# A change to a kernel

A Trainium2 kernel in raw Bass for eight cores. Each change is traced through the code before it is run; then its result is given, and at the end why.

## The inputs

From the reference program:

~~~python
kernel_name = 'mk_adaln_d1_jaxref_1024_5a232f'
~~~

The reference program's inputs, by name, type and shape, before any split over the cores:

~~~text
L0_attn_x: float32 [8, 4096, 1024]
L0_attn_norm1_w: float32 [1024]
L0_attn_norm1_b: float32 [1024]
L0_attn_wq: float32 [1024, 1024]
L0_attn_bq: float32 [1024]
L0_attn_wk: float32 [1024, 1024]
L0_attn_bk: float32 [1024]
L0_attn_wv: float32 [1024, 1024]
L0_attn_bv: float32 [1024]
L0_attn_wg: float32 [1024, 1024]
L0_attn_bg: float32 [1024]
L0_attn_wo: float32 [1024, 1024]
L0_attn_bo: float32 [1024]
L0_attn_gn_w: float32 [1024]
L0_attn_gn_b: float32 [1024]
L0_attn_norm2_w: float32 [1024]
L0_attn_norm2_b: float32 [1024]
L0_attn_w_in: float32 [1024, 5460]
L0_attn_b_in: float32 [5460]
L0_attn_w_out: float32 [2730, 1024]
L0_attn_b_out: float32 [1024]
L0_ffn_gamma1: float32 [1024]
L0_ffn_Wq: float32 [1024, 1024]
L0_ffn_bq: float32 [1024]
L0_ffn_Wdown: float32 [1024, 64]
L0_ffn_bdown: float32 [64]
L0_ffn_Wup: float32 [64, 2048]
L0_ffn_bup: float32 [2048]
L0_ffn_Wo: float32 [1024, 1024]
L0_ffn_bo: float32 [1024]
L0_ffn_gamma2: float32 [1024]
L0_ffn_Wg: float32 [1024, 8]
L0_ffn_bg: float32 [8]
L0_ffn_We: float32 [8, 1024, 1024]
L0_c: float32 [8, 1024]
L0_wmod: float32 [1024, 6144]
~~~

## The kernel

This version passes the check below. Parts that the changes do not touch are left out, as marked.

~~~python
import contextlib
import numpy as np
import concourse.bass as bass
import concourse.mybir as mybir
from concourse.bass_utils import run_bass_kernel_spmd
F32 = mybir.dt.float32
BF16 = mybir.dt.bfloat16
AF = mybir.ActivationFunctionType
ALU = mybir.AluOpType
AXL = mybir.AxisListType
D = 1024
NCH = 8
H = 16
HD = 64
T = 4096
TT = 256
NT = T // TT
CB = 128
NHID = 2730
NPD = 2816
NPC = 22
EPS1 = 1e-5
EPSR = 1e-6
INVD = 1.0 / D
def _gamma():
    return 1.0 - 2.0 ** (-5.0 - np.arange(H, dtype=np.float64))
def host_consts():
    gam = _gamma()
    n = np.arange(CB, dtype=np.float64)
    DT = np.zeros((128, H * 128), np.float32)
# ... lines 31 to 34 left out
    GCOLW = np.zeros((128, 1024), np.float32)
# ... lines 36 to 38 left out
    GROW = np.zeros((128, 8 * 128), np.float32)
# ... lines 40 to 42 left out
    GBLK = np.zeros((128, 8), np.float32)
# ... lines 44 to 49 left out
def fmv(v):
    return np.ascontiguousarray(np.asarray(v, np.float32).reshape(-1, 128).T)
# ... lines 52 to 66 left out
    def __init__(self, sems):
        self.sems, self.count = sems, {}
    def on(self, engine):
        self.engine = engine
        return self
    def go(self, ins, name):
        ins.then_inc(self.sems[name], 1)
        self.count[name] = self.count.get(name, 0) + 1
        self.name = name
    def settle(self):
        self.engine.wait_ge(self.sems[self.name], self.count[self.name])
    def __call__(self, ins, name):
        self.go(ins, name)
        self.settle()
def build(nc):
    def din(name, shape, dt=F32):
        return nc.dram_tensor(name, list(shape), dt, kind="ExternalInput").ap()
# ... lines 84 to 95 left out
    FMV = {"w1": NCH, "b1": NCH, "w2": NCH, "b2": NCH, "bq": NCH, "bk": NCH, "bg": NCH, "gnw": NCH,
# ... lines 97 to 101 left out
    ROWS = ("bv", "bo", "b_out")
    row_h = {k: din("row_" + k, [1, D]) for k in ROWS}
    CN = host_consts()
    cons_h = {k: din(k, v.shape) for k, v in CN.items()}
    out_h = nc.dram_tensor("out", [T, D], F32, kind="ExternalOutput").ap()
    def dsc(name, shape, dt=F32):
        return nc.dram_tensor(name, list(shape), dt, kind="Internal").ap()
    xb_s = dsc("xb_s", [T, D])
    x1_s = dsc("x1_s", [T, D])
    xf_s = dsc("xf_s", [T, D])
    MODS = ("sa", "A", "ga", "sb", "B", "gb")
    mod_s = dsc("mod_s", [6, 128, D])
    class Semaphores(dict):
        part = "s"
        def __missing__(self, name):
            self[name] = nc.alloc_semaphore(name=self.part + "_" + name)
            return self[name]
    S = Semaphores()
    dve_turn, act_turn, pool_turn = InTurn(S), InTurn(S), InTurn(S)
    def next_part(name):
        nc.clear_and_free_semaphores(list(S.values()))
        nc.all_engine_barrier()
        S.clear()
        S.part = name
        for turn in (dve_turn, act_turn, pool_turn):
            turn.count.clear()
    big = contextlib.ExitStack()
    def sb(name, shape, dt, stack):
        return stack.enter_context(nc.sbuf_tensor(name, list(shape), dt))
    NSUB = T // 128
    identb = sb("identb", [128, 128], BF16, big)
# ... lines 133 to 140 left out
    pb = [big.enter_context(nc.psum_tensor(f"pb{i}", [128, 512], F32)) for i in range(8)]
    fm = lambda k: fmt[k]
# ... lines 143 to 146 left out
    GCOLW = sb("sb_GCOLW", [128, D], BF16, wst)
    GBLK = sb("GBLK", [128, 8], F32, wst)
# ... lines 149 to 160 left out
    def strip_load(e, s, lo, hi, name):
        if s >= 3:
            e.wait_ge(S["mod_mm"], s - 2)
        e.dma_start(
            out=wstrips[s % 3][:].rearrange("p (c n) -> p c n", n=512)[:, lo:hi, :],
            in_=wmod_h[:, 512 * s:512 * (s + 1)].rearrange("(c p) n -> p c n", p=128)[:, lo:hi, :],
        ).then_inc(S[name + str(s % 3)], 16)
    def s_sync(e):
# ... lines 169 to 175 left out
        for k in FMV:
            e.dma_start(out=fm(k)[:], in_=fmv_h[k]).then_inc(S["small"], 16)
        e.dma_start(out=fbdown[:], in_=fbdown_h).then_inc(S["small"], 16)
        e.dma_start(out=GBLK[:], in_=cons_h["GBLKc"]).then_inc(S["small"], 16)
# ... lines 180 to 185 left out
        e.wait_ge(S["modst"], 16 * 4)
        e.wait_ge(S["small"], 16 * (2 + len(FMV)))
    def s_pool(e):
        for k in ("wq", "wk", "wv", "wg", "wo"):
            e.dma_start(out=wsb[k][:].rearrange("p (c n) -> p c n", n=D),
                        in_=W_h[k].rearrange("(c p) n -> p c n", p=128)).then_inc(S["w_ld"], 16)
        for dst, src in ((DTc, cons_h["DTc"]), (GROWc, cons_h["GROWc"]), (GCOLW, cons_h["GCOLWc"]),
                         (identb, cons_h["identc"])):
            e.dma_start(out=dst[:], in_=src).then_inc(S["w_ld"], 16)
        e.wait_ge(S["w_ld"], 16 * 9)
    def s_act(e):
        do = act_turn.on(e)
        e.wait_ge(S["cvec"], 16)
        do(e.activation(out=siluc[:], in_=c_sb[:], func=AF.Silu), "siluc")
# ... lines 200 to 209 left out
    def s_dve(e):
        do = dve_turn.on(e)
        e.wait_ge(S["siluc"], 1)
        do(e.tensor_copy(out=crep[:].rearrange("p (k m) -> p k m", m=128),
                         in_=siluc[:].unsqueeze(2).broadcast_to([128, 8, 128])), "crep")
# ... lines 215 to 220 left out
        for k, f in (("bv", browf), ("bo", browf), ("b_out", browf2)):
# ... lines 222 to 225 left out
            do(e.tensor_tensor(out=t[lo, :], in0=f[lo, :], in1=brhi[lo, :], op=ALU.subtract), "va")
        e.wait_ge(S["small"], 16 * (2 + len(FMV)))
        do(e.tensor_scalar_mul(out=fm("bq")[:], in0=fm("bq")[:], scalar1=0.125), "va")
        do(e.tensor_scalar_mul(out=fm("f_bq")[:], in0=fm("f_bq")[:], scalar1=0.125), "va")
# ... lines 230 to 238 left out
    def s_pe(e):
        e.wait_ge(S["crep"], 1)
        for s in range(12):
            e.wait_ge(S["stripS" + str(s % 3)], 16 * (s // 3 + 1))
            e.wait_ge(S["stripA" + str(s % 3)], 16 * (s // 3 + 1))
            if s >= 4:
                e.wait_ge(S["modE"], s - 3)
            for k in range(NCH):
                mm = e.matmul(pb[s % 4][:], crep[:, 128 * k:128 * (k + 1)],
                              wstrips[s % 3][:, 512 * k:512 * (k + 1)],
                              start=(k == 0), stop=(k == NCH - 1))
            mm.then_inc(S["mod_mm"], 1)
# ... lines 251 to 260 left out
    NH = 8
    hs = [sb("r_hs%d" % i, [128, D], F32, p1s) for i in range(NH)]
    hrs = [sb("r_hrs%d" % i, [128, D], BF16, p1s) for i in range(4)]
# ... lines 264 to 270 left out
    G = sb("r_G", [128, 512], F32, p1s)
# ... lines 272 to 281 left out
    SLOTS = range(-7, NSUB + 3)
# ... lines 283 to 287 left out
        tau, k = tiled(s)
# ... lines 289 to 298 left out
    def p1_sync(e):
# ... lines 300 to 311 left out
        for i in range(NH):
            e.wait_ge(S["xbst%d" % i], 16 * (NSUB // NH))
    def p1_pe(e):
        ring = []
        def ring_bank(freed):
            g = len(ring)
            if g >= 2:
                e.wait_ge(S[ring[g - 2][0]], ring[g - 2][1])
            ring.append(freed)
            return pb[2 + g % 2]
        def scores(s, half):
            q, k = tv(qf[s // 2 % 2]), tv(kf[s // 2 % 2])
            t0 = 128 * (s % 2)
            e.wait_ge(S["pE"], 28 * (s // 2) + 16)
            if 4 * s + 2 * half:
                e.wait_ge(S["sp"], 4 * s + 2 * half)
            for jj in range(4):
                j = 4 * half + jj
                for hh in range(2):
                    mm = e.matmul(pb[hh][:, 128 * jj:128 * (jj + 1)],
                                  k[64 * hh:64 * (hh + 1), j, t0:t0 + 128],
                                  q[64 * hh:64 * (hh + 1), j, t0:t0 + 128],
                                  start=True, stop=True, tile_position=(64 * hh, 0))
                    if jj == 3:
                        mm.then_inc(S["St"], 1)
# ... lines 337 to 352 left out
        def project_fm(tau, key, base):
            xv = tv(xnT[tau % 2])
            e.wait_ge(S["xTE"], 8 * (tau + 1))
            for j in range(NCH):
                bank = ring_bank(("pE", 28 * tau + base + j + 1))
                for kc in range(NCH):
                    mm = e.matmul(bank[:, 0:TT], wv_[key][:, kc, 128 * j:128 * (j + 1)], xv[:, kc, :],
                                  start=(kc == 0), stop=(kc == NCH - 1))
                mm.then_inc(S["pj"], 1)
        def project_v(tau):
            xv = tv(xnT[tau % 2])
            for i in range(4):
                b, hf = i // 2, i % 2
                bank = ring_bank(("pE", 28 * tau + 16 + i + 1))
                for kc in range(NCH):
                    e.matmul(bank[:, 0:512], xv[:, kc, 128 * b:128 * (b + 1)],
                             wv_["wv"][:, kc, 512 * hf:512 * (hf + 1)], start=(kc == 0), stop=False)
                e.matmul(bank[:, 0:512], sel_rows("bv"), bias_rows("bv", hf),
                         start=False, stop=True).then_inc(S["pj"], 1)
        def key_transposes(s):
            tau, k = tiled(s)
            if tile_ok(tau) and k == 0:
                e.wait_ge(S["xTE"], 8 * tau + 4)
            if s:
                e.wait_ge(S["G"], s)
            for j in range(NCH):
                tr = e.transpose(pb[4][:].bitcast(BF16)[:, 128 * j:128 * (j + 1)],
                                 tv(kf[s // 2 % 2])[:, j, 128 * (s % 2):128 * (s % 2 + 1)], identb[:])
            tr.then_inc(S["kT"], 1)
        def output(n):
            w = wf[:].rearrange("p (c t) -> p c t", t=128)
            e.wait_ge(S["gt"], n + 1)
            for hf in range(2):
                bank = ring_bank(("xb", 2 * n + hf + 1))
                for c in range(NCH):
                    e.matmul(bank[:, 0:512], w[:, c, :], wv_["wo"][:, c, 512 * hf:512 * (hf + 1)],
                             start=(c == 0), stop=False)
                e.matmul(bank[:, 0:512], sel_rows("bo"), bias_rows("bo", hf),
                         start=False, stop=True).then_inc(S["wo"], 1)
        def gate_transposes(n):
            e.wait_ge(S["gn"], 16 * (n + 1))
            if n:
                e.wait_ge(S["gTE"], 8 * n)
            e.wait_ge(S["xTE"], 8 * min((n + 1) // 2 + 2, NT))
            for c in range(NCH):
                tr = e.transpose(pb[5][:].bitcast(BF16)[:, 128 * c:128 * (c + 1)],
                                 gnb[:, 128 * c:128 * (c + 1)], identb[:])
            tr.then_inc(S["gT"], 1)
# ... lines 401 to 449 left out
        do = act_turn.on(e)
        pe_group = {}
        def evict(out, n, func, **kw):
            g = pe_group["n"] = pe_group.get("n", 0) + 1
            e.wait_ge(S["pj"], g)
            bank = pb[2 + ring_of[g - 1] % 2]
            do.go(e.activation(out=out, in_=bank[:, 0:n], func=func, **kw), "pE")
        def normalise(n, h):
            do.go(e.activation(out=gnb[:, 64 * h:64 * (h + 1)],
                               in_=pb[6 + h // 8][:, 64 * (h % 8):64 * (h % 8 + 1)], func=AF.Identity,
                               scale=gst[:, 64 + h:65 + h], bias=gst[:, 80 + h:81 + h]), "gn")
# ... lines 461 to 560 left out
        do = dve_turn.on(e)
        do(e.memset(G[:], 0.0), "va")
        do(e.memset(Gbd[:], 0.0), "zero")
        def masked(s, half):
            for hh in range(2):
                o = 128 * (8 * hh + 4 * half)
                e.wait_ge(S["St"], 4 * s + 2 * half + 2)
                do.go(e.tensor_tensor(out=spt[:, o:o + 512], in0=pb[hh][:], in1=DTc[:, o:o + 512],
                                      op=ALU.mult), "sp")
# ... lines 570 to 689 left out
    def p2_sync(e):
        def load_norm(n):
            if n >= 4:
                e.wait_ge(S["nrm"], n - 3)
            e.dma_start(out=xb2[n % 4][:], in_=xb_s[128 * n:128 * (n + 1), :],
                        ).then_inc(S["xb%d" % (n % 4)], 16)
        def half(dram, h):
            return dram[128 * (h // 2):128 * (h // 2 + 1), 512 * (h % 2):512 * (h % 2 + 1)]
        def load_residual(h):
            if h >= 2:
                e.wait_ge(S["x1"], h - 1)
            e.dma_start(out=xr2[h % 2][:], in_=half(x_h, h)).then_inc(S["xr%d" % (h % 2)], 16)
            if h >= 3:
                e.wait_ge(S["x1st%d" % (h % 3)], 16 * (h // 3))
            e.dma_start(out=xo2[h % 3][:], in_=half(xb_s, h)).then_inc(S["xo%d" % (h % 3)], 16)
# ... lines 705 to 718 left out
        for i in range(3):
            e.wait_ge(S["x1st%d" % i], 16 * len(range(i, 2 * NSUB, 3)))
    def p2_pool(e):
        for i in range(11):
            e.dma_start(out=winv[:, :, 512 * i:512 * (i + 1)],
                        in_=winp_h[:, 512 * i:512 * (i + 1)].rearrange("(c p) n -> p c n", p=128),
                        ).then_inc(S["winp%d" % i], 16)
        e.dma_start(out=woutv, in_=woutp_h.rearrange("(c p) n -> p c n", p=128)).then_inc(S["wout"], 16)
        e.wait_ge(S["wout"], 16)
    def p2_pe(e):
        def norm_transposes(t, fills):
            for f in fills:
                if f == 0:
                    e.wait_ge(S["nrm"], 4 * (t + 1))
                if 4 * t + f >= 2:
                    e.wait_ge(S["xTE"], 2 * (4 * t + f - 1))
                for c in range(2):
                    for i in range(4):
                        tr = e.transpose(
                            pb[4 + f % 2][:].bitcast(BF16)[:, 512 * c + 128 * i:512 * c + 128 * (i + 1)],
                            nr2[i][:, 128 * (2 * f + c):128 * (2 * f + c + 1)], identb[:])
                tr.then_inc(S["xT"], 1)
        def output(t, i):
            n = 4 * t + i
            if i == 0:
                e.wait_ge(S["sv"], NPC * (t + 1))
            if n == 0:
                e.wait_ge(S["wout"], 16)
            for hf in range(2):
                bank = pb[6 + hf]
                if n:
                    e.wait_ge(S["ps"], 2 * (n - 1) + hf + 1)
                for j in range(NPC):
                    e.matmul(bank[:, 0:512], sv3[:, j, 128 * i:128 * (i + 1)],
                             woutv[:, j, 512 * hf:512 * (hf + 1)], start=(j == 0), stop=False)
                e.matmul(bank[:, 0:512], sel_rows("b_out"), bias_rows("b_out", hf),
                         start=False, stop=True).then_inc(S["wo"], 1)
# ... lines 756 to 777 left out
    def p2_act(e):
        do = act_turn.on(e)
        def rstd(t):
            e.wait_ge(S["bn"], 4 * (t + 1))
            if t:
                e.wait_ge(S["nrm"], 4 * t)
            do(e.activation(out=ln2[:], in_=mv2[:].rearrange("p (i k) -> p i k", k=2)[:, :, 1],
                            func=AF.Ln, bias=np.float32(EPS1)), "aa")
            do.go(e.activation(out=rs2[:], in_=ln2[:], func=AF.Exp, scale=np.float32(-0.5)), "rs")
        def norm_out(t):
            if t:
                e.wait_ge(S["uv"], 2 * NPC * t)
            for f in range(4):
                e.wait_ge(S["xT"], 4 * t + f + 1)
                for c in range(2):
                    ch = 2 * f + c
                    do.go(e.activation(out=xt2v[:, ch, :],
                                       in_=pb[4 + f % 2][:].bitcast(BF16)[:, 512 * c:512 * (c + 1)],
                                       func=AF.Identity, scale=fm("w2")[:, ch:ch + 1],
                                       bias=fm("b2")[:, ch:ch + 1]), "xTE")
        rstd(0)
        norm_out(0)
        for t in range(NT2):
            for j in range(NPC):
# ... lines 802 to 805 left out
                do.go(e.activation(out=su2[m % 2][:], in_=pb[2 * (j % 2)][:, 0:TT2], func=AF.Silu,
                                   bias=fm("cuv")[:, 2 * j:2 * j + 1]), "su")
                if j == 11 and t + 1 < NT2:
                    rstd(t + 1)
            if t + 1 < NT2:
                norm_out(t + 1)
    def p2_dve(e):
        do = dve_turn.on(e)
        def stats(n):
            i = n % 4
            e.wait_ge(S["xb%d" % i], 16 * (n // 4 + 1))
            if n >= 4:
                e.wait_ge(S["rs"], n // 4)
            for hf in range(2):
                do(e.bn_stats(out=bst2[:, 6 * hf:6 * (hf + 1)],
                              in_=xb2[i][:, 512 * hf:512 * (hf + 1)]), "va")
            do(e.bn_aggr(out=mv2[:, 2 * i:2 * i + 2], in_=bst2[:]), "bn")
        def normalise(n):
            i = n % 4
            e.wait_ge(S["rs"], n // 4 + 1)
            if n >= 4:
                e.wait_ge(S["xT"], 4 * (n // 4))
            do.go(e.tensor_scalar(out=nr2[i][:], in0=xb2[i][:], scalar1=mv2[:, 2 * i:2 * i + 1],
                                  scalar2=rs2[:, i:i + 1], op0=ALU.subtract, op1=ALU.mult), "nrm")
# ... lines 830 to 833 left out
        for t in range(NT2):
            if t:
                e.wait_ge(S["wo"], 8 * t)
            for j in range(NPC):
# ... lines 838 to 840 left out
                do.go(e.scalar_tensor_tensor(out=sv3[:, j, :], in0=pb[2 * (j % 2) + 1][:, 0:TT2],
                                             scalar=fm("cuv")[:, 2 * j + 1:2 * j + 2],
                                             in1=su2[m % 2][:], op0=ALU.add, op1=ALU.mult), "sv")
                if t + 1 < NT2 and j in (2, 4, 6, 8):
                    stats(4 * (t + 1) + j // 2 - 1)
                if t + 1 < NT2 and j in (14, 16, 18, 20):
                    normalise(4 * (t + 1) + j // 2 - 7)
            for h in range(8 * t, 8 * t + 8):
# ... lines 849 to 852 left out
                e.wait_ge(S["wo"], h + 1)
                do(e.tensor_tensor(out=o, in0=pb[6 + h % 2][:, 0:512], in1=o, op=ALU.add), "ps")
                do(e.tensor_tensor(out=o, in0=o, in1=garep[:, cols], op=ALU.mult), "va")
                e.wait_ge(S["xr%d" % (h % 2)], 16 * (h // 2 + 1))
                do.go(e.tensor_tensor(out=o, in0=o, in1=xr2[h % 2][:], op=ALU.add), "x1")
    with nc.Block() as blk:
        blk.sync(p2_sync)
# ... lines 860 to 867 left out
    p3s = contextlib.ExitStack()
# ... lines 869 to 871 left out
    fWo_sb = sb("fWo_sb", [128, NCH * D], BF16, p3s)
    Brep = sb("Brep", [128, D], F32, p3s)
    sbrep = sb("sbrep", [128, D], F32, p3s)
    borep = sb("borep", [128, D], F32, p3s)
    qmask = sb("qmask", [128, 64], F32, p3s)
    x1b = [sb("x1b%d" % i, [128, D], F32, p3s) for i in range(3)]
    hbs = [sb("hb%d" % i, [128, D], F32, p3s) for i in range(7)]
    hrs = [sb("hr%d" % i, [128, D], BF16, p3s) for i in range(4)]
    hnT = [sb("hnT%d" % i, [128, NCH * TT], BF16, p3s) for i in range(2)]
    Qs = [sb("Qs%d" % i, [128, NCH * TT], BF16, p3s) for i in range(2)]
    Kc = [sb("Kc%d" % i, [128, 2 * NCH * TT], BF16, p3s) for i in range(2)]
    Vf = sb("Vf", [128, NCH * TT], BF16, p3s)
    VT = [sb("VT%d" % i, [128, NCH * TT], BF16, p3s) for i in range(2)]
    z_bf = sb("z_bf", [HD, TT], BF16, p3s)
    Sm = sb("Sm", [128, D], F32, p3s)
    Pm = sb("Pm", [128, D], BF16, p3s)
    PT = [sb("PT%d" % i, [128, D], BF16, p3s) for i in range(2)]
    Of = [sb("Of%d" % i, [128, D], BF16, p3s) for i in range(2)]
    sq_junk = sb("sq_junk", [128, D], BF16, p3s)
    bst = sb("bst", [128, 12], F32, p3s)
    mv = sb("mv", [128, 4 * 2], F32, p3s)
# ... lines 893 to 896 left out
    smx = sb("smx", [128, 48], F32, p3s)
    wqv = fWq_sb[:].rearrange("p (c n) -> p c n", n=D)
    wdv = fWd_sb[:].rearrange("p (c n) -> p c n", n=HD)
    wov = fWo_sb[:].rearrange("p (c n) -> p c n", n=D)
    Smv = Sm[:].rearrange("p (g c) -> p g c", c=64)
    Pmv = Pm[:].rearrange("p (g c) -> p g c", c=64)
    SLOTS = range(-6, NSUB + 1)
    tiled = lambda s: (s // 2 + 1, s % 2)
    def p3_sync(e):
        e.dma_start(out=borep[:], in_=fborep_h).then_inc(S["k3"], 16)
        e.dma_start(out=qmask[:], in_=cons_h["qmaskc"]).then_inc(S["k3"], 16)
        e.dma_start(out=Brep[:], in_=mod_s[4]).then_inc(S["k3"], 16)
        e.dma_start(out=sbrep[:], in_=mod_s[3]).then_inc(S["k3"], 16)
        for s in SLOTS:
            n = s + 6
            if n < NSUB:
                if n >= 3:
                    e.wait_ge(S["h3"], n - 2)
                e.dma_start(out=x1b[n % 3][:], in_=x1_s[128 * n:128 * (n + 1), :],
                            ).then_inc(S["x13_%d" % (n % 3)], 16)
            if s >= 1:
                n = s - 1
                e.wait_ge(S["xf3"], 2 * n + 2)
                e.dma_start(out=xf_s[128 * n:128 * (n + 1), :], in_=hbs[n % 7][:],
                            ).then_inc(S["xf3st%d" % (n % 7)], 16)
        for i in range(7):
            e.wait_ge(S["xf3st%d" % i], 16 * len(range(i, NSUB, 7)))
    def p3_pe(e):
        def head_transposes(tau):
            for b in range(2):
                if tau:
                    e.wait_ge(S["vTE3"], 2 * tau)
                for c in range(4):
                    for k in range(2):
                        s = 2 * tau + k
                        if b + c == 0:
                            e.wait_ge(S["hr3"], s + 1)
                        tr = e.transpose(
                            pb[4 + 3 * b][:].bitcast(BF16)[:, 256 * c + 128 * k:256 * c + 128 * (k + 1)],
                            hrs[s % 4][:, 128 * (4 * b + c):128 * (4 * b + c + 1)], identb[:])
                tr.then_inc(S["hT3"], 1)
        def project(tau, k):
            hv = hnT[tau % 2][:].rearrange("p (c t) -> p c t", t=TT)
            n = 33 * tau + 17 * k
            if k == 0:
                e.wait_ge(S["hTE3"], 8 * (tau + 1))
                if n:
                    e.wait_ge(S["pE3"], n - 1)
                for kc in range(NCH):
                    mm = e.matmul(pb[2 + n % 2][0:HD, 0:TT], wdv[:, kc, :], hv[:, kc, :],
                                  start=(kc == 0), stop=(kc == NCH - 1))
                mm.then_inc(S["pj3"], 1)
                n += 1
            for j in range(4 * k, 4 * k + 4):
                if n >= 2:
                    e.wait_ge(S["pE3"], n - 1)
                for kc in range(NCH):
                    mm = e.matmul(pb[2 + n % 2][:, 0:TT], wqv[:, kc, 128 * j:128 * (j + 1)],
                                  hv[:, kc, :], start=(kc == 0), stop=(kc == NCH - 1))
                mm.then_inc(S["pj3"], 1)
                n += 1
                for kind in range(3):
                    e.wait_ge(S["pE3"], max(n - 1, 33 * tau + 1))
                    e.matmul(pb[2 + n % 2][:, 0:TT],
                             fWu_sb[:, D * kind + 128 * j:D * kind + 128 * (j + 1)], z_bf[:],
                             start=True, stop=True).then_inc(S["pj3"], 1)
                    n += 1
        def value_transposes(tau):
            e.wait_ge(S["pE3"], 33 * (tau + 1))
            e.wait_ge(S["hTE3"], 8 * (tau + 1))
            if tau:
                e.wait_ge(S["OE3"], 8 * tau)
            for b in range(2):
                for g in range(8):
                    tr = e.transpose(pb[4 + 3 * b][:].bitcast(BF16)[:, 128 * g:128 * (g + 1)],
                                     Vf[:, 128 * (8 * b + g):128 * (8 * b + g + 1)], identb[:])
                tr.then_inc(S["vT3"], 1)
        def scores(s):
            q, kk = Qs[s // 2 % 2], Kc[s // 2 % 2]
            e.wait_ge(S["pE3"], 33 * (s // 2 + 1))
            if s:
                e.wait_ge(S["Sm3"], 2 * s)
            for g in range(8):
                for q4 in range(4):
                    quad = 32 * (s % 2) + 4 * g + q4
                    for par in range(2):
                        mm = e.matmul(
                            pb[par][32 * q4:32 * (q4 + 1), 64 * g:64 * (g + 1)],
                            q[64 * par:64 * (par + 1), 32 * quad:32 * (quad + 1)],
                            kk[64 * par:64 * (par + 1), 64 * quad:64 * (quad + 1)],
                            start=True, stop=True, tile_position=(64 * par, 32 * q4))
                        if g == 7 and q4 == 3:
                            mm.then_inc(S["S3"], 1)
        def values(s):
            v, p = VT[s // 2 % 2], PT[s % 2]
            e.wait_ge(S["vTE3"], 2 * (s // 2 + 1))
            e.wait_ge(S["PT3"], s + 1)
            e.wait_ge(S["hTE3"], 8 * min(s // 2 + 2, NT))
            if s:
                e.wait_ge(S["xf3"], 2 * s)
            for g in range(8):
                vo = 128 * (8 * (s % 2) + g)
                for par in range(2):
                    for sw in range(2):
                        vc, pc = vo + 64 * (par ^ sw), 64 * (8 * par + g) + 32 * sw
                        for q4 in range(4):
                            rows = slice(32 * q4, 32 * (q4 + 1))
                            mm = e.matmul(pb[4 + q4][64 * par:64 * (par + 1), 32 * g:32 * (g + 1)],
                                          v[rows, vc:vc + 64], p[rows, pc:pc + 32],
                                          start=(sw == 0), stop=(sw == 1),
                                          tile_position=(32 * q4, 64 * par))
                            if g == 7 and par + sw == 2:
                                mm.then_inc(S["O3"], 1)
        def output(s):
            o = Of[s % 2][:].rearrange("p (j t) -> p j t", t=128)
            e.wait_ge(S["OE3"], 4 * s + 4)
            for hf in range(2):
                for j in range(NCH):
                    mm = e.matmul(pb[5 + hf][:, 0:512], o[:, j, :], wov[:, j, 512 * hf:512 * (hf + 1)],
                                  start=(j == 0), stop=(j == NCH - 1))
                mm.then_inc(S["wo3"], 1)
        e.wait_ge(S["w3"], 16 * 4)
        for s in SLOTS:
            tau, k = tiled(s)
            if 0 <= s < NSUB:
                scores(s)
            if 0 <= s < NSUB and k == 0:
                value_transposes(s // 2)
            if s >= 1:
                output(s - 1)
            if 0 <= tau < NT:
                if k == 0:
                    head_transposes(tau)
                project(tau, k)
            if 0 <= s < NSUB:
                values(s)
    def p3_act(e):
        do = act_turn.on(e)
        def head_out(tau, b):
            hv = hnT[tau % 2][:].rearrange("p (c t) -> p c t", t=TT)
            e.wait_ge(S["hT3"], 2 * tau + b + 1)
            if tau >= 2 and b == 0:
                e.wait_ge(S["pj3"], 33 * (tau - 1))
            for c in range(4):
                do.go(e.activation(out=hv[:, 4 * b + c, :],
                                   in_=pb[4 + 3 * b][:].bitcast(BF16)[:, 256 * c:256 * (c + 1)],
                                   func=AF.Copy, scale=fm("gamma1")[:, 4 * b + c:4 * b + c + 1]), "hTE3")
        def project_out(tau, k):
            qv3 = Qs[tau % 2][:].rearrange("p (q j t) -> p q j t", t=4, j=NCH)
            kv3 = Kc[tau % 2][:].rearrange("p (q s j t) -> p q s j t", s=2, t=4, j=NCH)
            vv3 = Vf[:].rearrange("p (q j t) -> p q j t", t=4, j=NCH)
            n = 33 * tau + 17 * k
            if k == 0:
                e.wait_ge(S["pj3"], n + 1)
                do.go(e.activation(out=z_bf[:], in_=pb[2 + n % 2][0:HD, 0:TT], func=AF.Identity,
                                   bias=fbdown[:]), "pE3")
                n += 1
                if tau >= 2:
                    e.wait_ge(S["S3"], 4 * (tau - 1))
            if tau and k == 0:
                e.wait_ge(S["vT3"], 2 * tau)
            for j in range(4 * k, 4 * k + 4):
                e.wait_ge(S["pj3"], n + 1)
                quads = lambda bank: bank[:, 0:TT].rearrange("p (q t) -> p q t", t=4)
                do.go(e.activation(out=qv3[:, :, j], in_=quads(pb[2 + n % 2]), func=AF.Identity,
                                   scale=np.float32(0.125), bias=fm("f_bq")[:, j:j + 1]), "pE3")
                n += 1
                for kind in range(3):
                    e.wait_ge(S["pj3"], n + 1)
                    dst = vv3[:, :, j] if kind == 2 else kv3[:, :, kind, j]
                    do.go(e.activation(out=dst, in_=quads(pb[2 + n % 2]), func=AF.Identity,
                                       bias=fm("f_bup")[:, 8 * kind + j:8 * kind + j + 1]), "pE3")
                    n += 1
        def values_out(tau):
            if tau >= 2:
                e.wait_ge(S["O3"], 8 * (tau - 1))
            for b in range(2):
                e.wait_ge(S["vT3"], 2 * tau + b + 1)
                do.go(e.activation(out=VT[tau % 2][:, D * b:D * (b + 1)],
                                   in_=pb[4 + 3 * b][:].bitcast(BF16)[:, 0:D], func=AF.Copy), "vTE3")
        for s in SLOTS:
            tau, k = tiled(s)
            proj = 0 <= tau < NT
            if 0 <= s < NSUB and k == 0:
                values_out(s // 2)
            if proj and k == 0:
                head_out(tau, 0)
            if 0 <= s < NSUB:
                e.wait_ge(S["sub3"], s + 1)
                do.go(e.activation(out=Sm[:], in_=Sm[:], func=AF.Exp), "exp3")
            if proj:
                if k == 0:
                    head_out(tau, 1)
                project_out(tau, k)
            if 0 <= s + 4 < NSUB:
                n = s + 4
                i = n % 4
                e.wait_ge(S["h3"], n + 1)
                do(e.activation(out=sq_junk[:], in_=hbs[n % 7][:], func=AF.Square,
                                accum_out=ssq3[:, i:i + 1]), "aa")
                do(e.activation(out=ln3[:, i:i + 1], in_=ssq3[:, i:i + 1], func=AF.Ln,
                                scale=np.float32(INVD), bias=np.float32(EPSR)), "aa")
                do(e.activation(out=rho3[:, i:i + 1], in_=ln3[:, i:i + 1], func=AF.Exp,
                                scale=np.float32(-0.5)), "aa")
                if n >= 4:
                    e.wait_ge(S["hT3"], 2 * ((n - 4) // 2 + 1))
                do.go(e.activation(out=hrs[i][:], in_=hbs[n % 7][:], func=AF.Copy,
                                   scale=rho3[:, i:i + 1]), "hr3")
            if 0 <= s + 5 < NSUB:
                n = s + 5
                i = n % 4
                e.wait_ge(S["bn3"], n + 1)
                do(e.activation(out=ln3[:, 4 + i:5 + i], in_=mv[:, 2 * i + 1:2 * i + 2], func=AF.Ln,
                                bias=np.float32(EPS1)), "aa")
                do.go(e.activation(out=rstd3[:, i:i + 1], in_=ln3[:, 4 + i:5 + i], func=AF.Exp,
                                   scale=np.float32(-0.5)), "rs3")
    def p3_dve(e):
        do = dve_turn.on(e)
        e.wait_ge(S["k3"], 16 * 4)
        for s in SLOTS:
            if s >= 1:
                n = s - 1
                ov = Of[n % 2][:].rearrange("p (j g q t) -> p g q j t", g=8, q=4, t=4)
                if n >= 2:
                    e.wait_ge(S["wo3"], 2 * (n - 1))
                for q4 in range(4):
                    e.wait_ge(S["O3"], 4 * n + 4)
                    do.go(e.tensor_copy(
                        out=ov[:, :, q4],
                        in_=pb[4 + q4][:, 0:256].rearrange("p (g j t) -> p g j t", t=4, j=NCH)), "OE3")
            if 0 <= s < NSUB:
                for hb in range(2):
                    e.wait_ge(S["S3"], 2 * s + 2)
                    do(e.tensor_tensor(
                        out=Smv[:, 8 * hb:8 * (hb + 1), :],
                        in0=pb[hb][:, 0:512].rearrange("p (g c) -> p g c", c=64),
                        in1=qmask[:].unsqueeze(1).broadcast_to([128, 8, 64]), op=ALU.add), "Sm3")
                do(e.reduce_max(out=smx[:, 0:16], in_=Smv, axis=AXL.X), "va")
                do(e.tensor_tensor(out=Smv, in0=Smv,
                                   in1=smx[:, 0:16].unsqueeze(2).broadcast_to([128, 16, 64]),
                                   op=ALU.subtract), "sub3")
            if s >= 1:
                n = s - 1
                e.wait_ge(S["hb3"], n + 1)
                for hf in range(2):
                    e.wait_ge(S["wo3"], 2 * n + hf + 1)
                    do.go(e.tensor_tensor(out=hbs[n % 7][:, 512 * hf:512 * (hf + 1)],
                                          in0=pb[5 + hf][:, 0:512],
                                          in1=hbs[n % 7][:, 512 * hf:512 * (hf + 1)], op=ALU.add), "xf3")
            if 0 <= s + 4 < NSUB:
                n = s + 4
                i = n % 4
                e.wait_ge(S["rs3"], n + 1)
                if n >= 7:
                    e.wait_ge(S["xf3st%d" % (n % 7)], 16 * (n // 7))
                do(e.scalar_tensor_tensor(out=hbs[n % 7][:], in0=x1b[n % 3][:],
                                          scalar=mv[:, 2 * i:2 * i + 1], in1=Brep[:],
                                          op0=ALU.subtract, op1=ALU.mult), "va")
                do(e.scalar_tensor_tensor(out=hbs[n % 7][:], in0=hbs[n % 7][:],
                                          scalar=rstd3[:, i:i + 1], in1=sbrep[:],
                                          op0=ALU.mult, op1=ALU.add), "h3")
            if 0 <= s < NSUB:
                e.wait_ge(S["exp3"], s + 1)
                do(e.reduce_sum(out=smx[:, 16:32], in_=Smv, axis=AXL.X), "va")
                do(e.reciprocal(out=smx[:, 32:48], in_=smx[:, 16:32]), "va")
                do(e.tensor_tensor(out=Pmv, in0=Smv,
                                   in1=smx[:, 32:48].unsqueeze(2).broadcast_to([128, 16, 64]),
                                   op=ALU.mult), "va")
                if s >= 2:
                    e.wait_ge(S["O3"], 4 * (s - 1))
                do(e.transpose(out=PT[s % 2][:], in_=Pm[:]), "PT3")
            if 0 <= s + 5 < NSUB:
                n = s + 5
                i = n % 4
                e.wait_ge(S["x13_%d" % (n % 3)], 16 * (n // 3 + 1))
                for hf in range(2):
                    do(e.bn_stats(out=bst[:, 6 * hf:6 * (hf + 1)],
                                  in_=x1b[n % 3][:, 512 * hf:512 * (hf + 1)]), "va")
                do(e.bn_aggr(out=mv[:, 2 * i:2 * i + 2], in_=bst[:]), "bn3")
    def p3_pool(e):
# ... lines 1177 to 1181 left out
            e.dma_start(out=we_sb[x][:].rearrange("p (c n) -> p c n", n=D),
                        in_=fWe_h[x].rearrange("(c p) n -> p c n", p=128)).then_inc(S["we%d" % x], 16)
        do = pool_turn.on(e)
        e.wait_ge(S["k3"], 16 * 4)
        for n in range(NSUB):
            e.wait_ge(S["hr3"], n + 1)
            do.go(e.tensor_tensor(out=hbs[n % 7][:], in0=hbs[n % 7][:], in1=borep[:], op=ALU.add), "hb3")
        e.wait_ge(S["w3"], 16 * 4)
    with nc.Block() as blk:
        blk.sync(p3_sync)
        blk.gpsimd(p3_pool)
        blk.vector(p3_dve)
        blk.scalar(p3_act)
# ... lines 1195 to 1197 left out
    NM = T // 512
# ... lines 1199 to 1216 left out
    NG = 64
    PREP = 5
    def p4_sync(e):
        e.dma_start(out=bgrep[:], in_=fbgrep_h).then_inc(S["k4"], 16)
        e.dma_start(out=gbrep[:], in_=mod_s[5]).then_inc(S["gb4"], 16)
        def load(m):
            if m >= 2:
                e.wait_ge(S["out%d" % (m % 2)], 64 * (m // 2))
            e.dma_start(out=accs[m % 2][:].rearrange("p (s n) -> p s n", n=D),
                        in_=xf_s[512 * m:512 * (m + 1), :].rearrange("(s p) n -> p s n", p=128),
                        ).then_inc(S["xf4_%d" % (m % 2)], 16)
        def load_x1(n):
            if n >= 2:
                e.wait_ge(S["fin4"], n - 1)
            e.dma_start(out=x14[n % 2][:], in_=x1_s[128 * n:128 * (n + 1), :],
                        ).then_inc(S["x14_%d" % (n % 2)], 16)
        def store(n):
            e.wait_ge(S["fin4"], n + 1)
            e.dma_start(out=out_h[128 * n:128 * (n + 1), :],
                        in_=accs[n // 4 % 2][:, D * (n % 4):D * (n % 4 + 1)],
                        ).then_inc(S["out%d" % (n // 4 % 2)], 16)
# ... lines 1238 to 1251 left out
    def p4_pe(e):
        def prepare(m):
            for c in range(NCH):
                bank = pb[6 + c // 2 % 2]
                half = bank[:].bitcast(BF16)[:, 512 * (c % 2):512 * (c % 2 + 1)]
                n = 8 * m + c
                if c % 2 == 0 and n >= 4:
                    e.wait_ge(S["hTE4"], n - 2)
                if m and c == 0:
                    e.wait_ge(S["lg4"], m)
                for i in range(4):
                    if c == 0:
                        e.wait_ge(S["hr4"], 4 * m + i + 1)
                    tr = e.transpose(half[:, 128 * i:128 * (i + 1)],
                                     hr4[i][:, 128 * c:128 * (c + 1)], identb[:])
                tr.then_inc(S["hT4"], 1)
            hv = h2T[m % 2][:].rearrange("p (c t) -> p c t", t=512)
            e.wait_ge(S["hTE4"], 8 * (m + 1))
            for i in range(4):
# ... lines 1271 to 1294 left out
        do = act_turn.on(e)
# ... lines 1296 to 1322 left out
        do = dve_turn.on(e)
# ... lines 1324 to 1355 left out
        do = pool_turn.on(e)
# ... lines 1357 to 1379 left out
def pair_columns(w):
    w = w.reshape(-1, NCH, 2, 2, HD)
    return np.ascontiguousarray(np.concatenate(
        [v.reshape(-1, D) for v in (w[:, :, :, 0], w[:, :, ::-1, 0], w[:, :, :, 1])], axis=1))
def fm_pairs(b):
    return np.ascontiguousarray(pair_columns(b).reshape(3 * NCH, 128).T)
def make_shared(inputs):
# ... lines 1387 to 1390 left out
    CN = host_consts()
# ... lines 1392 to 1425 left out
~~~

## The check

Each version is built for the chip and then run in the instruction-level simulator with its race detector on. The run must end, and the outputs must be finite and agree with the reference within bounds. A version can fail by a data race, a semaphore race, a deadlock, NaN or inf, wrong values, a read of memory that it has not written, or a refusal by the build. The simulator fills memory that was never written with NaN and refuses most reads of bytes that still belong to an earlier tile. The race detector takes semaphore waits and drains, with what follows from them, as order. Queue order serves between TensorE's matmuls and transposes, except in the row-tile case below; on another engine it does not order a compute instruction's write after an earlier compute instruction's read, whatever the distance. It also counts as data races, when nothing orders them, two engines on one PSUM bank and 32-partition quadrant, reads included; two matmuls from different row tiles of one tiling mode into one bank and quadrant; and two Pool instructions in which different Q7 cores both read or both write the same 16 partitions, the cores being counted from each operand's start partition. A wait on an engine's compute instruction covers its earlier compute instructions. Most reads of SBUF or PSUM bytes last written under another tensor's name are refused, padding included.

## Change 1, to the kernel above

~~~diff
--- before.py
+++ after.py
@@ -875,12 +875,12 @@
     borep = sb("borep", [128, D], F32, p3s)
     qmask = sb("qmask", [128, 64], F32, p3s)
     x1b = [sb("x1b%d" % i, [128, D], F32, p3s) for i in range(3)]
-    hbs = [sb("hb%d" % i, [128, D], F32, p3s) for i in range(7)]
+    hbs = [sb("hb%d" % i, [128, D], F32, p3s) for i in range(8)]
     hrs = [sb("hr%d" % i, [128, D], BF16, p3s) for i in range(4)]
     hnT = [sb("hnT%d" % i, [128, NCH * TT], BF16, p3s) for i in range(2)]
     Qs = [sb("Qs%d" % i, [128, NCH * TT], BF16, p3s) for i in range(2)]
     Kc = [sb("Kc%d" % i, [128, 2 * NCH * TT], BF16, p3s) for i in range(2)]
-    Vf = sb("Vf", [128, NCH * TT], BF16, p3s)
+    Vf = [sb("Vf%d" % i, [128, NCH * TT], BF16, p3s) for i in range(2)]
     VT = [sb("VT%d" % i, [128, NCH * TT], BF16, p3s) for i in range(2)]
     z_bf = sb("z_bf", [HD, TT], BF16, p3s)
     Sm = sb("Sm", [128, D], F32, p3s)
@@ -900,7 +900,7 @@
     wov = fWo_sb[:].rearrange("p (c n) -> p c n", n=D)
     Smv = Sm[:].rearrange("p (g c) -> p g c", c=64)
     Pmv = Pm[:].rearrange("p (g c) -> p g c", c=64)
-    SLOTS = range(-6, NSUB + 1)
+    SLOTS = range(-7, NSUB + 1)
     tiled = lambda s: (s // 2 + 1, s % 2)
     def p3_sync(e):
         e.dma_start(out=borep[:], in_=fborep_h).then_inc(S["k3"], 16)
@@ -908,7 +908,7 @@
         e.dma_start(out=Brep[:], in_=mod_s[4]).then_inc(S["k3"], 16)
         e.dma_start(out=sbrep[:], in_=mod_s[3]).then_inc(S["k3"], 16)
         for s in SLOTS:
-            n = s + 6
+            n = s + 7
             if n < NSUB:
                 if n >= 3:
                     e.wait_ge(S["h3"], n - 2)
@@ -917,28 +917,30 @@
             if s >= 1:
                 n = s - 1
                 e.wait_ge(S["xf3"], 2 * n + 2)
-                e.dma_start(out=xf_s[128 * n:128 * (n + 1), :], in_=hbs[n % 7][:],
-                            ).then_inc(S["xf3st%d" % (n % 7)], 16)
-        for i in range(7):
-            e.wait_ge(S["xf3st%d" % i], 16 * len(range(i, NSUB, 7)))
+                e.dma_start(out=xf_s[128 * n:128 * (n + 1), :], in_=hbs[n % 8][:],
+                            ).then_inc(S["xf3st%d" % (n % 8)], 16)
+        for i in range(8):
+            e.wait_ge(S["xf3st%d" % i], 16 * (NSUB // 8))
     def p3_pe(e):
         def head_transposes(tau):
+            s = 2 * tau - 3
             for b in range(2):
-                if tau:
-                    e.wait_ge(S["vTE3"], 2 * tau)
+                if s >= 1:
+                    e.wait_ge(S["OE3"], 4 * s)
+                    e.wait_ge(S["vTE3"], 2 * (s // 2 + 1))
                 for c in range(4):
                     for k in range(2):
-                        s = 2 * tau + k
+                        n = 2 * tau + k
                         if b + c == 0:
-                            e.wait_ge(S["hr3"], s + 1)
+                            e.wait_ge(S["hr3"], n + 1)
                         tr = e.transpose(
                             pb[4 + 3 * b][:].bitcast(BF16)[:, 256 * c + 128 * k:256 * c + 128 * (k + 1)],
-                            hrs[s % 4][:, 128 * (4 * b + c):128 * (4 * b + c + 1)], identb[:])
+                            hrs[n % 4][:, 128 * (4 * b + c):128 * (4 * b + c + 1)], identb[:])
                 tr.then_inc(S["hT3"], 1)
-        def project(tau, k):
+        def project(tau, k, part):
             hv = hnT[tau % 2][:].rearrange("p (c t) -> p c t", t=TT)
             n = 33 * tau + 17 * k
-            if k == 0:
+            if part == 0 and k == 0:
                 e.wait_ge(S["hTE3"], 8 * (tau + 1))
                 if n:
                     e.wait_ge(S["pE3"], n - 1)
@@ -946,8 +948,8 @@
                     mm = e.matmul(pb[2 + n % 2][0:HD, 0:TT], wdv[:, kc, :], hv[:, kc, :],
                                   start=(kc == 0), stop=(kc == NCH - 1))
                 mm.then_inc(S["pj3"], 1)
-                n += 1
-            for j in range(4 * k, 4 * k + 4):
+            n += 1 - k + 8 * part
+            for j in range(4 * k + 2 * part, 4 * k + 2 * part + 2):
                 if n >= 2:
                     e.wait_ge(S["pE3"], n - 1)
                 for kc in range(NCH):
@@ -965,11 +967,11 @@
             e.wait_ge(S["pE3"], 33 * (tau + 1))
             e.wait_ge(S["hTE3"], 8 * (tau + 1))
             if tau:
-                e.wait_ge(S["OE3"], 8 * tau)
+                e.wait_ge(S["OE3"], 4 * 2 * tau)
             for b in range(2):
                 for g in range(8):
                     tr = e.transpose(pb[4 + 3 * b][:].bitcast(BF16)[:, 128 * g:128 * (g + 1)],
-                                     Vf[:, 128 * (8 * b + g):128 * (8 * b + g + 1)], identb[:])
+                                     Vf[tau % 2][:, 128 * (8 * b + g):128 * (8 * b + g + 1)], identb[:])
                 tr.then_inc(S["vT3"], 1)
         def scores(s):
             q, kk = Qs[s // 2 % 2], Kc[s // 2 % 2]
@@ -991,7 +993,7 @@
             v, p = VT[s // 2 % 2], PT[s % 2]
             e.wait_ge(S["vTE3"], 2 * (s // 2 + 1))
             e.wait_ge(S["PT3"], s + 1)
-            e.wait_ge(S["hTE3"], 8 * min(s // 2 + 2, NT))
+            e.wait_ge(S["hTE3"], 8 * min((s + 3) // 2 + 1, NT))
             if s:
                 e.wait_ge(S["xf3"], 2 * s)
             for g in range(8):
@@ -1018,44 +1020,47 @@
         e.wait_ge(S["w3"], 16 * 4)
         for s in SLOTS:
             tau, k = tiled(s)
+            if s >= 1:
+                values(s - 1)
             if 0 <= s < NSUB:
                 scores(s)
+            if 0 <= tau < NT:
+                project(tau, k, 0)
             if 0 <= s < NSUB and k == 0:
                 value_transposes(s // 2)
+            if k == 1 and 0 <= tau + 1 < NT:
+                head_transposes(tau + 1)
             if s >= 1:
                 output(s - 1)
             if 0 <= tau < NT:
-                if k == 0:
-                    head_transposes(tau)
-                project(tau, k)
-            if 0 <= s < NSUB:
-                values(s)
+                project(tau, k, 1)
     def p3_act(e):
         do = act_turn.on(e)
-        def head_out(tau, b):
+        def head_out(tau):
             hv = hnT[tau % 2][:].rearrange("p (c t) -> p c t", t=TT)
-            e.wait_ge(S["hT3"], 2 * tau + b + 1)
-            if tau >= 2 and b == 0:
+            if tau >= 2:
                 e.wait_ge(S["pj3"], 33 * (tau - 1))
-            for c in range(4):
-                do.go(e.activation(out=hv[:, 4 * b + c, :],
-                                   in_=pb[4 + 3 * b][:].bitcast(BF16)[:, 256 * c:256 * (c + 1)],
-                                   func=AF.Copy, scale=fm("gamma1")[:, 4 * b + c:4 * b + c + 1]), "hTE3")
-        def project_out(tau, k):
+            for b in range(2):
+                e.wait_ge(S["hT3"], 2 * tau + b + 1)
+                for c in range(4):
+                    do.go(e.activation(out=hv[:, 4 * b + c, :],
+                                       in_=pb[4 + 3 * b][:].bitcast(BF16)[:, 256 * c:256 * (c + 1)],
+                                       func=AF.Copy, scale=fm("gamma1")[:, 4 * b + c:4 * b + c + 1]),
+                          "hTE3")
+        def project_out(tau, k, part):
             qv3 = Qs[tau % 2][:].rearrange("p (q j t) -> p q j t", t=4, j=NCH)
             kv3 = Kc[tau % 2][:].rearrange("p (q s j t) -> p q s j t", s=2, t=4, j=NCH)
-            vv3 = Vf[:].rearrange("p (q j t) -> p q j t", t=4, j=NCH)
+            vv3 = Vf[tau % 2][:].rearrange("p (q j t) -> p q j t", t=4, j=NCH)
             n = 33 * tau + 17 * k
-            if k == 0:
+            if k == 0 and part == 0:
                 e.wait_ge(S["pj3"], n + 1)
                 do.go(e.activation(out=z_bf[:], in_=pb[2 + n % 2][0:HD, 0:TT], func=AF.Identity,
                                    bias=fbdown[:]), "pE3")
-                n += 1
                 if tau >= 2:
                     e.wait_ge(S["S3"], 4 * (tau - 1))
-            if tau and k == 0:
-                e.wait_ge(S["vT3"], 2 * tau)
-            for j in range(4 * k, 4 * k + 4):
+                    e.wait_ge(S["vT3"], 2 * (tau - 1))
+            n += 1 - k + 8 * part
+            for j in range(4 * k + 2 * part, 4 * k + 2 * part + 2):
                 e.wait_ge(S["pj3"], n + 1)
                 quads = lambda bank: bank[:, 0:TT].rearrange("p (q t) -> p q t", t=4)
                 do.go(e.activation(out=qv3[:, :, j], in_=quads(pb[2 + n % 2]), func=AF.Identity,
@@ -1077,22 +1082,22 @@
         for s in SLOTS:
             tau, k = tiled(s)
             proj = 0 <= tau < NT
+            if proj:
+                project_out(tau, k, 0)
             if 0 <= s < NSUB and k == 0:
                 values_out(s // 2)
-            if proj and k == 0:
-                head_out(tau, 0)
+            if k == 1 and 0 <= tau + 1 < NT:
+                head_out(tau + 1)
             if 0 <= s < NSUB:
                 e.wait_ge(S["sub3"], s + 1)
                 do.go(e.activation(out=Sm[:], in_=Sm[:], func=AF.Exp), "exp3")
             if proj:
-                if k == 0:
-                    head_out(tau, 1)
-                project_out(tau, k)
-            if 0 <= s + 4 < NSUB:
-                n = s + 4
+                project_out(tau, k, 1)
+            if 0 <= s + 5 < NSUB:
+                n = s + 5
                 i = n % 4
                 e.wait_ge(S["h3"], n + 1)
-                do(e.activation(out=sq_junk[:], in_=hbs[n % 7][:], func=AF.Square,
+                do(e.activation(out=sq_junk[:], in_=hbs[n % 8][:], func=AF.Square,
                                 accum_out=ssq3[:, i:i + 1]), "aa")
                 do(e.activation(out=ln3[:, i:i + 1], in_=ssq3[:, i:i + 1], func=AF.Ln,
                                 scale=np.float32(INVD), bias=np.float32(EPSR)), "aa")
@@ -1100,10 +1105,10 @@
                                 scale=np.float32(-0.5)), "aa")
                 if n >= 4:
                     e.wait_ge(S["hT3"], 2 * ((n - 4) // 2 + 1))
-                do.go(e.activation(out=hrs[i][:], in_=hbs[n % 7][:], func=AF.Copy,
+                do.go(e.activation(out=hrs[i][:], in_=hbs[n % 8][:], func=AF.Copy,
                                    scale=rho3[:, i:i + 1]), "hr3")
-            if 0 <= s + 5 < NSUB:
-                n = s + 5
+            if 0 <= s + 6 < NSUB:
+                n = s + 6
                 i = n % 4
                 e.wait_ge(S["bn3"], n + 1)
                 do(e.activation(out=ln3[:, 4 + i:5 + i], in_=mv[:, 2 * i + 1:2 * i + 2], func=AF.Ln,
@@ -1135,24 +1140,16 @@
                 do(e.tensor_tensor(out=Smv, in0=Smv,
                                    in1=smx[:, 0:16].unsqueeze(2).broadcast_to([128, 16, 64]),
                                    op=ALU.subtract), "sub3")
-            if s >= 1:
-                n = s - 1
-                e.wait_ge(S["hb3"], n + 1)
-                for hf in range(2):
-                    e.wait_ge(S["wo3"], 2 * n + hf + 1)
-                    do.go(e.tensor_tensor(out=hbs[n % 7][:, 512 * hf:512 * (hf + 1)],
-                                          in0=pb[5 + hf][:, 0:512],
-                                          in1=hbs[n % 7][:, 512 * hf:512 * (hf + 1)], op=ALU.add), "xf3")
-            if 0 <= s + 4 < NSUB:
-                n = s + 4
+            if 0 <= s + 5 < NSUB:
+                n = s + 5
                 i = n % 4
                 e.wait_ge(S["rs3"], n + 1)
-                if n >= 7:
-                    e.wait_ge(S["xf3st%d" % (n % 7)], 16 * (n // 7))
-                do(e.scalar_tensor_tensor(out=hbs[n % 7][:], in0=x1b[n % 3][:],
+                if n >= 8:
+                    e.wait_ge(S["xf3st%d" % (n % 8)], 16 * (n // 8))
+                do(e.scalar_tensor_tensor(out=hbs[n % 8][:], in0=x1b[n % 3][:],
                                           scalar=mv[:, 2 * i:2 * i + 1], in1=Brep[:],
                                           op0=ALU.subtract, op1=ALU.mult), "va")
-                do(e.scalar_tensor_tensor(out=hbs[n % 7][:], in0=hbs[n % 7][:],
+                do(e.scalar_tensor_tensor(out=hbs[n % 8][:], in0=hbs[n % 8][:],
                                           scalar=rstd3[:, i:i + 1], in1=sbrep[:],
                                           op0=ALU.mult, op1=ALU.add), "h3")
             if 0 <= s < NSUB:
@@ -1165,8 +1162,16 @@
                 if s >= 2:
                     e.wait_ge(S["O3"], 4 * (s - 1))
                 do(e.transpose(out=PT[s % 2][:], in_=Pm[:]), "PT3")
-            if 0 <= s + 5 < NSUB:
-                n = s + 5
+            if s >= 1:
+                n = s - 1
+                e.wait_ge(S["hb3"], n + 1)
+                for hf in range(2):
+                    e.wait_ge(S["wo3"], 2 * n + hf + 1)
+                    do.go(e.tensor_tensor(out=hbs[n % 8][:, 512 * hf:512 * (hf + 1)],
+                                          in0=pb[5 + hf][:, 0:512],
+                                          in1=hbs[n % 8][:, 512 * hf:512 * (hf + 1)], op=ALU.add), "xf3")
+            if 0 <= s + 6 < NSUB:
+                n = s + 6
                 i = n % 4
                 e.wait_ge(S["x13_%d" % (n % 3)], 16 * (n // 3 + 1))
                 for hf in range(2):
@@ -1185,7 +1190,7 @@
         e.wait_ge(S["k3"], 16 * 4)
         for n in range(NSUB):
             e.wait_ge(S["hr3"], n + 1)
-            do.go(e.tensor_tensor(out=hbs[n % 7][:], in0=hbs[n % 7][:], in1=borep[:], op=ALU.add), "hb3")
+            do.go(e.tensor_tensor(out=hbs[n % 8][:], in0=hbs[n % 8][:], in1=borep[:], op=ALU.add), "hb3")
         e.wait_ge(S["w3"], 16 * 4)
     with nc.Block() as blk:
         blk.sync(p3_sync)
~~~

### Trace

1. Hunks in order.
- Buffers: `hbs` 7→8 tiles; `Vf` becomes two tiles.
- `SLOTS` starts at -7. The sync queue loads `n = s + 7`; stores use `n % 8` and `xf3st0..7`.
- `head_transposes`: runs at odd slots one slot ahead, banks pb4/pb7, with waits on `OE3` and `vTE3`.
- `project`/`project_out`: split by `part`, banks pb2/pb3, counts `pj3`/`pE3`.
- `value_transposes`: reads `Vf[tau % 2]`; the `OE3` expression is equal to the old one.
- `values`: new `hTE3` index.
- PE loop: `values(s - 1)` opens the slot; `output` sits before part 1.
- ACT: `head_out` is merged and moved; square/`hr3` work on `s+5`, `rs3` on `s+6`.
- DVE: `xf3` goes after `PT3`; `h3` uses `s+5`, `bn3` uses `s+6`.
- Pool: `n % 8`.

2. Space. `hbs` adds 4 KiB and `Vf` 4 KiB per partition. Visible phase-3 tiles sum to about 141 KiB before, but the expert weights, `fWq_sb` and the persistent tiles are declared in lines left out, so the total cannot be formed. The growth remains an unresolved risk and nothing printed shows an overflow.

3. Do the projection counts still match? For k=0, part 0, n starts at 33·tau, z takes that number, then `n += 1 - k + 8 * part` gives 33tau+1; j=0,1 consume eight. Part 1 recomputes to 33tau+9 and ends at 33tau+17. For k=1 the parts start at 33tau+17 and +25 and end at 33tau+33. ACT has the same formula. `pE3 >= n-1` means item n-2 has left the bank. `z_bf` for a new tau is written after `pj3 >= 33tau+1`, which covers the previous up-projections. The numbering agrees on both engines.

4. Which slot carries which head? `head_transposes(tau)` runs at s=2tau-3: tau 0 at -3, 1 at -1, 2 at 1, 15 at 27. At s=29, tau+1=16 is excluded. It needs `hr3 >= 2tau+2 = s+5`; ACT at slot s-1 makes n=s+4, count s+5. At -3 that means n=0 and 1, made at -5 and -4. Available in time.

5. pb4/pb7, is every earlier reader finished at `head_transposes`? At s=1: `OE3 >= 4` covers values(0), `vTE3 >= 2` covers value transposes 0. At s=15: 60 is the count after values(14), and 16 the count after value transposes 7. At s=-1 neither of these two waits is issued; does head 1 overwrite head 0 while ACT reads it? At s=-2 PE ran `project(0,0,0)`, which waits `hTE3 >= 8`. Closed by that line.

6. `value_transposes(0)` at s=0 waits `pE3 >= 33` and `hTE3 >= 8`, yet head 1 was put into pb4/pb7 at s=-1. Is 16 needed? The same slot calls `project(1, 0, 0)` first, with `e.wait_ge(S["hTE3"], 8 * (tau + 1))` = 16. In general `project(s//2+1,0,0)` supplies it. At s=30 no project runs, but the last head, 15, was waited for by project(15) at s=28. `OE3 >= 8*tau` = 4s covers values(s-1), just issued.

7. `values(n)`, in slot n+1. `vTE3 >= 2*(n//2+1)` covers that tau's value copies. `hTE3`: n=1 gives 8*3=24, head 2 issued at s=1; n=2 gives 24, no later head; n=31 gives min(18,16)*8=128. Banks pb5/pb6 need output(n-1) read: `xf3 >= 2n` gives it. OE3 of values(n-1) was already waited by `output(n-1)` at slot n, count 4n. `output(s-1)` waits `OE3 >= 4s`, so DVE has left pb5/pb6. Row tiles still have separate banks `pb[4 + q4]`; scores use pb0/pb1.

8. Operand buffers. `Vf[tau%2]` is rewritten from tau=2 after `vT3 >= 2*(tau-1)`: at tau=2, 2, which is tau 0's two banks. `Qs`/`Kc`: `S3 >= 4*(tau-1)`; two increments per slot make 4 after scores(0) and scores(1). `hnT`: `pj3 >= 33*(tau-1)` covers all of tau-2. `VT`: `O3 >= 8*(tau-1)` covers values(2tau-3). `PT[s%2]`: `O3 >= 4*(s-1)` covers values(s-2). `Of`: `wo3 >= 2*(n-1)` covers output(n-2). All hold.

9. `hbs` ring. h3 for n=8 waits `xf3st0 >= 16`, the first store; n=31 waits `xf3st7 >= 48`, three stores. The store waits `xf3`, which waits `hb3`, which waits `hr3`, so ACT and Pool accesses are covered too. NSUB=32, so the final 16*4 per semaphore is exact. The Trainium skill's DMA page warns against sharing a semaphore between DMAs in flight; each slot here has its own, and reuse follows its wait.

10. Statistics and inputs. The x1b load n=3 waits `h3 >= 1`, after tile 0's last read. `mv` column i is overwritten by n=s+6; n-4=s+2 was used at DVE slot s-3, and that h3 waited `rs3`, so ACT's read is done. `rstd3` is rewritten after `bn3 >= n+1`, which follows that h3. `hrs[i]` at n=6 waits `hT3 >= 4`, head 1 complete. ACT's own scratch reuse is ordered by intervening `aa` settles.

11. Can the new order deadlock? Startup: load at -7, bn3 and rs3 at -6, h3 and hr3 at -5. Middle slot s=10: PE `values(9)` needs PT3 10 (DVE slot 9), hTE3 56 (head 6, ACT slot 9) and xf3 18 (DVE slot 9, tile 8). DVE opens with O3 40 from that call, giving OE3 40 for value transposes. ACT part 0 precedes values_out; PE does output(9) before part 1; DVE's exp3 depends on ACT values_out, already fed. DVE xf3 then finds wo3 20, after which bn3 16 releases ACT's end of slot. Odd s=11: PE head 7 wants OE3 44, which DVE issues first. h3 16 needs rs3 16 from ACT slot 10. End s=32: values(31), OE3 128, output(31), xf3 64, last store. No cycle.

12. Is DVE's delayed xf3 racing with Sm or PSUM use? It touches pb5/pb6 and `hbs`; the next PE writer of those banks is `values(s)` with `xf3 >= 2s`. Closed.

13. Weighing. No fault is found in the printed lines. The riskiest new access is the early head transposes into pb4/pb7, closed by `OE3 >= 4 * s`, `vTE3` and the leading `project` wait on `hTE3`. The residual is the unseen SBUF total with 8 KiB added. The forecast is a pass.

Verdict before the run: it passes the check (chance of passing: 86 in 100).

### Result

The version passed the check. It also gave the right result on a Trainium2 chip.

## Why change 1 passed

A near version deadlocked:

~~~text
DeadlockException: Deadlock detected!
simulate(): machine quiescent with 5 timeline(s) still parked — deadlock:
  Core 0: DVE waits for SP, SP waits for DVE.
  Core 0: DVE is stuck at I-21180 (EventSemaphore, just before kernel.py:1149): h_xf3st7 (Sem113) is 0 and must be >= 16. SP I-20853 (DMACopy, kernel.py:920) would add 16, but comes 25 instructions after I-20828, where SP is stuck; 3 more instructions would add to it.
  Core 0: SP is stuck at I-20828 (EventSemaphore, just before kernel.py:920): h_xf3 (Sem105) is 2 and must be >= 4. DVE I-21197 (TensorTensor, kernel.py:1170) would add 1, but comes 17 instructions after I-21180, where DVE is stuck; 61 more instructions would add to it.
[cut]
~~~

From that version to this one:

~~~diff
--- before.py
+++ after.py
@@ -1145,6 +1145,6 @@
                 i = n % 4
                 e.wait_ge(S["rs3"], n + 1)
-                if n >= 7:
-                    e.wait_ge(S["xf3st%d" % (n % 8)], 16 * (n // 7))
+                if n >= 8:
+                    e.wait_ge(S["xf3st%d" % (n % 8)], 16 * (n // 8))
                 do(e.scalar_tensor_tensor(out=hbs[n % 8][:], in0=x1b[n % 3][:],
                                           scalar=mv[:, 2 * i:2 * i + 1], in1=Brep[:],
~~~

The eighth `hbs` tile moves the first reuse from tile 7 to tile 8. Tiles 0 to 7 write fresh tiles. The passing guard is `if n >= 8:` with `16 * (n // 8)`: tile 8 waits for `xf3st0` at 16, tile 0's store, and tile 31 for `xf3st7` at 48, the stores of tiles 7, 15 and 23.

The near version kept `n >= 7` and `n // 7` beside `n % 8`. At n=7 (slot 2) the DVE therefore waits for `xf3st7 >= 16`, which the store of tile 7 would be the first to raise. That is the message: `xf3st7` is 0 and must be 16. The SP is stuck at `xf3 >= 4`, the store of tile 1, with `xf3` at 2. In the changed DVE order the `xf3` adds of tile 1 come after the `h3` block in the same slot, so the stuck DVE cannot make them. The named pair closes the cycle.

The deciding rule, read from the code and confirmed by the message, is that a slot's wait must count only stores of earlier tenants. In the first kernel 7 was the ring depth in guard, divisor and modulus alike, so the same line was sound. The reordered loops hold apart from this: `head_transposes` waits on `OE3` and `vTE3` before reusing pb4 and pb7.

The trace in hindsight. Step 9 decided it, by finding that tile 8 waits for `xf3st0` at 16 and tile 31 for `xf3st7` at 48; the near run is the deadlock that those numbers exclude.

Step 2 is false: "about 141 KiB before"; the printed phase-3 tiles sum to about 137.

Step 11 is false as counts: "bn3 16" and "rs3 16"; for tile 16 both waits ask for 17. Its ordering still stands.

Step 2 could not form the SBUF total from left-out lines; the successful build settles that the added 8 KiB fit.

To carry over. When a ring of buffers gets one more tile, check that the first guarded index, the divisor and the modulus of its reuse wait all carry the new depth, and run by hand the first index past the old depth.
